# A change to a kernel

A Trainium2 kernel in raw Bass. Each change is traced through the code before it is run; then its result is given, and at the end why.

## The inputs

The reference program's inputs, by name, type and shape:

~~~text
x: float32 [256, 1024]
src: int32 [8192]
dst: int32 [8192]
L0_gnn_W_hh: float32 [2048, 1024]
L0_gnn_b_hh: float32 [1024]
L0_gnn_W_oo: float32 [2048, 1024]
L0_gnn_b_oo: float32 [1024]
L0_gnn_W_ho: float32 [2048, 1024]
L0_gnn_b_ho: float32 [1024]
L0_gnn_W_a: float32 [1024, 1]
L0_gnn_b_a: float32 [1]
L0_gnn_W_hn: float32 [2048, 1024]
L0_gnn_b_hn: float32 [1024]
L0_gnn_W_on: float32 [2048, 1024]
L0_gnn_b_on: float32 [1024]
L1_gnn_W: float32 [1024, 1024]
L1_gnn_a: float32 [1, 2048]
~~~

## The kernel

This version passes the check below. Parts that the changes do not touch are left out, as marked.

~~~python
from contextlib import ExitStack
import concourse.bass as bass
from concourse import mybir
P = 128
N = 256
D = 1024
E = 8192
NH = 64
E_HH, E_OO = 128, 640
E_ST = E_HH + E_OO
E_HO = E - E_ST
JH = E_HO // P
JS = JH // 2
JO = E_OO // P
Q = 64
NC = (N // Q) ** 2
U = 8
NL = 58
NM = 4
NT = NL + NM
LAG = 4
NR = 4
AHEAD = (18, 24, 36, 42)
MLAG = 6
POOL_LOWS = (20, 34, 38, 44, 50)
NG = 3
KC = D // P
NS = 4
NB = 4
SLOPE, EPS_L1, EPS_LN = 0.1, 1e-5, 1e-5
BIG = 3.0e38
# ... lines 32 to 36 left out
ALU = mybir.AluOpType
ACT = mybir.ActivationFunctionType
AX = mybir.AxisListType.X
def gnn_two_layers(nc, x, src, dst, W_hh, b_hh, W_oo, b_oo, W_ho, b_ho, W_a, b_a, W_hn, b_hn, W_on, b_on,
                   L1_W, L1_a, out):
    ctx = ExitStack()
    with ctx:
        def sb(name, shape, dt=F32, stack=ctx):
            return stack.enter_context(nc.sbuf_tensor(name, shape, dt))
        def sem(name):
            return ctx.enter_context(nc.semaphore(name))
# ... lines 48 to 85 left out
        rest = sb("rest", [P, 1 + JO])
        before_oh = ExitStack()
        tile_oh = sb("tile_oh", [P, JS, NT], BF16, before_oh)
        before_oh.close()
        before_shift = ExitStack()
        oh_dist = sb("oh_dist", [P, 2, 2, 2 * P], BF16, before_shift)
        before_shift.close()
        shift_f = sb("shift_f", [P, 2 * P])
        shift = sb("shift", [P, 2 * P], F32R)
        before_pick = ExitStack()
        pick_f = sb("pick_f", [Q, 2 * P], F32, before_pick)
        pick = sb("pick", [Q, 2 * P], F32R, before_pick)
        before_pick.close()
        oh = sb("oh", [P, 2, 2, 2 * P], F32R)
        before_ends = ExitStack()
        cum = sb("cum", [P, NC, JH], F32, before_ends)
        before_ends.close()
        sc = sb("sc", [P, U, 3, Q])
        junk = sb("junk", [P, D], BF16)
        small = sb("small", [P, 64])
        dots, dot_parts = (small[:, k:k + 4].rearrange("p (h k) -> p h k", h=2) for k in (34, 38))
        y_sums, less_mean, squares, rstd = (small[:, k:k + 4] for k in (46, 50, 54, 58))
        slopes = small[:, 14:16]
        eps_ln = sb("eps_ln", [P, 1])
        warm = sb("warm", [P, 2])
        deviations = sb("deviations", [P, 2])
        ba_bc = sb("ba_bc", [P, 1])
# ... lines 113 to 116 left out
        S_log = sb("S_log", [P, 3, 2, N])
        S_cnt = sb("S_cnt", [P, 3, 2, N])
# ... lines 119 to 134 left out
        hh_x = sb("hh_x", [P, 2, KC, P], F32, before_halves)
# ... lines 136 to 173 left out
        mixed_row = sb("mixed_row", [P, D], F32, regions)
# ... lines 175 to 177 left out
        PT = sb("PT", [P, 2, N], F32, last)
# ... lines 179 to 181 left out
        x1 = sb("x1", [P, 2, D], F32, last)
        h1 = sb("h1", [P, 2, D], F32, last)
        y1 = sb("y1", [P, 2, D], F32, last)
        y2 = sb("y2", [P, 2, D], F32, last)
        bn_parts = sb("bn_parts", [Q, 2, D], F32R, last)
        last.close()
        bn_rows = y2[0:Q]
        hi_apart = [hi_2[:], hi_3[:], hi_45[:, 1, :], hi_45[:, 0, :], hi_01[:, 0, :], hi_01[:, 1, :]]
        hi_early = [hi_2[:], hi_3[:], hi_w[:], oh[:].rearrange("p a b c -> p (a b c)")]
        soft = junk[:].bitcast(F32)
        mixed_rows = [b_ho_bc[:], bias_bc[:, 1, :], bias_bc[:, 0, :], mixed_row[:]]
        mixed_src = [behind_hi_01[:, 0:N], S_log[:, 2, 0, :], S_log[:, 2, 1, :], S_cnt[:, 2, 0, :]]
        tab_dram = [nc.dram_tensor(f"table{k}_scratch", [N, D], F32, kind="Internal").ap() for k in range(2)]
        ho_dram = [nc.dram_tensor(f"ho_table{k}_scratch", [N, D], F32, kind="Internal").ap() for k in range(2)]
        key_dram = nc.dram_tensor("key_rows_scratch", [2, NL, P], U8, kind="Internal").ap()
        ps = ctx.enter_context(nc.psum_tensor("ps", [P, 4096], F32))
        G0, G1 = ps[:, 0:2048], ps[:, 2048:4096]
        def flat(T, a=0, b=KC):
            return T[:, a:b, :].rearrange("p c n -> p (c n)")
        def row_of(t):
            return rows[:, t - 1, :] if t <= NR else last_rows[:]
        def bank(b):
            return ps[:, b * 512:(b + 1) * 512]
        def sums_place(t):
            return (1, 2, 1)[t] if t < NG else 1 + (t + 2) % NG
        def tile_sums(t):
            return ps[:, sums_place(t) * D:(sums_place(t) + 1) * D]
# ... lines 209 to 211 left out
        indices_in = sem("indices_in")
        x_rows_in = sem("x_rows_in")
        tabs_out = [sem(f"tabs_out{k}") for k in range(2)]
        sources_in = [sem(f"sources_in{t}") for t in range(JO)]
        rows_in = [sem(f"rows_in{t}") for t in range(JO)]
        ho_out = [sem(f"ho_out{k}") for k in range(3)]
        mixed_src_in = [sem(f"mixed_src_in{k}") for k in range(NM)]
        mixed_in = [sem(f"mixed_in{k}") for k in range(NM)]
        mixed_oh_made = sem("mixed_oh_made")
        mixed_reduced = sem("mixed_reduced")
        mixed_made = sem("mixed_made")
        mixed_scattered = sem("mixed_scattered")
        eps_made = sem("eps_made")
        ident_made = sem("ident_made")
        st_dist_made = sem("st_dist_made")
        st_oh_made = sem("st_oh_made")
        consts_in = sem("consts_in")
        biases_in = sem("biases_in")
        w_in = [sem(f"w_in{i}") for i in range(NS)]
        hi_made = sem("hi_made")
        lo_made = sem("lo_made")
        lo_pool = sem("lo_pool")
        chunk_used = sem("chunk_used")
        pool_done = sem("pool_done")
        dve_done = sem("dve_done")
        setup_done = sem("setup_done")
        pe_step = sem("pe_step")
        act_step = sem("act_step")
        dve_step = sem("dve_step")
# ... lines 241 to 270 left out
        END = {"ooA": 8, "ooB": 16, "hoA": 30, "hh": 40, "hoB": 48, "hn": 76, "upd": 80, "h1": 88}
        UX = END["hoB"] + 2 * NB + 2
        def by_pool(n):
            return END["hoB"] <= n < UX
        def split(n):
            return chunks[n][0] != "hh"
        def late(n):
            return n >= END["upd"]
        def apart(n):
            return END["hoB"] + NB <= n < UX or END["upd"] <= n < END["upd"] + 4
        def hi_count(n):
            return sum(split(m) for m in range(n + 1))
        def in_ring(n):
            return [m for m in range(n + 1) if split(m) and not apart(m)]
        def ring(n):
            return (len(in_ring(n)) - 1) % NB
        def halves(n):
            in_place = lo_in_raw[:, n // 2 % NS, n % 2, :]
            if late(n):
                return (hi_early[n - END["upd"]] if apart(n) else W_hi[:, ring(n), :]), in_place
            if apart(n):
                return hi_apart[n - END["hoB"] - NB], in_place
            return W_hi[:, ring(n), :], W_lo[:, ring(n), :]
        def lo_count(n, pool):
            return sum(split(m) and by_pool(m) == pool for m in range(n + 1))
        PE_STAGES = ["xT0a", "xT0b", "xT1", "totals", "x_rowsT", "perm0", "perm1", "keysT", "hoB_0", "hoB_1", "PT", "zT0", "zT1", "q1", "shift0", "shift1",
                     "x1T0a", "x1T0b", "x1T1", "h_0", "h_1", "albc", "sums", "hp0", "hp1", "hp2"]
        ACT_STAGES = ["xT0a", "xT0b", "xT1", "hh_x", "ooB_out", "C_hh", "C_oo", "A_rows0", "A_rows1", "L_oo", "L_hh", "B_rows0", "B_rows1", "counts", "parts", "soft0", "soft1", "zT0", "both0", "zT1",
                      "both1", "q0_low", "q1_low", "sd0", "x1T0a", "sd1", "x1T0b", "x1T1", "h1_0", "h1_1a",
                      "exp0", "exp1", "h1_1", "h_exp0", "h_relu0", "h_exp1", "h_relu1", "h_exp2", "h_relu2", "sd2", "sd3", "out3"]
        DVE_STAGES = ["xT0a", "xT0b", "xT1", "tot", "totals", "columns", "ooA_out", "placed0", "placed1", "keys", "key_u8", "hoA_b",
                      "hoA_lo", "means", "hoB_lo0", "hoB_lo", "maxima", "P", "PT", "zT0", "parts",
                      "zT1", "mean0", "x1_0a", "x1T0a", "x1_0b", "mean1", "x1_1", "x1T0b", "x1T1", "dots0", "dots1a", "al", "dots1",
                      "ET0", "ET1", "row_sums", "mean2", "mean3", "out0", "scale3", "out1"]
        def pe_at(s):
            return PE_STAGES.index(s) + 1
        def act_at(s):
            return ACT_STAGES.index(s) + 1
        def dve_at(s):
            return DVE_STAGES.index(s) + 1
        block = ctx.enter_context(nc.Block())
        @block.sync
        def _(sp):
            def x_half(k):
                own = slice(k * D // 2, (k + 1) * D // 2)
                sp.dma_start(x_nat[:, :, own], x[:, own].rearrange("(h p) d -> p h d", p=P)).then_inc(x_in[k], 16)
            x_half(0)
            for n, (name, W, k) in enumerate(stream):
# ... lines 319 to 333 left out
                if n == NS - 1:
                    sp.dma_start(bias_bc[:, 1, :], b_oo.partition_broadcast(P)).then_inc(biases_in, 16)
                    sp.dma_start(wa_bc[:], W_a.rearrange("d o -> (d o)").partition_broadcast(P)).then_inc(consts_in, 16)
                    sp.dma_start(ba_bc[:], b_a.partition_broadcast(P)).then_inc(consts_in, 16)
                    for to, b in ((bias_bc[:, 0, :], b_hh), (b_ho_bc[:], b_ho)):
                        sp.dma_start(to, b.partition_broadcast(P)).then_inc(biases_in, 16)
# ... lines 340 to 345 left out
        def _(pool):
            mine = [0]
            def link(ins):
                mine[0] += 1
                ins.then_inc(pool_done, 1)
                pool.wait_ge(pool_done, mine[0])
            ga = nc.gpsimd
            exact = dict(allow_small_or_imprecise_dtypes=True)
            ga.memset(eps_ln[:], EPS_LN).then_inc(eps_made, 1)
            link(ga.memset(ident[:], 0.0))
            ga.affine_select(out=ident[:], in_=ident[:], compare_op=ALU.not_equal, fill=1.0, base=0, pattern=[[-1, P]],
                             channel_multiplier=1).then_inc(ident_made, 1)
            ga.iota(irow[:], pattern=[[1, N + 1]], base=0, channel_multiplier=0, **exact).then_inc(pool_done, 1)
            ga.memset(gate[:], 1.0).then_inc(pool_done, 1)
            ga.memset(tri[:], 1.0).then_inc(pool_done, 1)
            ga.memset(ones_b[:], 1.0).then_inc(pool_done, 1)
            ga.memset(ones_f[:], 1.0).then_inc(pool_done, 1)
            ga.memset(zero_b[:], 0.0).then_inc(pool_done, 1)
            pool.wait_ge(pool_done, 7)
            mine[0] = 7
# ... lines 366 to 370 left out
            link(ga.tensor_scalar(pcol[:, 1:2], pcol[:, 0:1], -1.0, None, ALU.mult))
            ga.nop().then_inc(setup_done, 1)
            pool.wait_ge(indices_in, 64)
            for k in range(2):
                pool.indirect_dma_start(x_rows[:, k, :], None, x, bass.IndirectOffsetOnAxis(st_col[:, k, 0:1], 0)) \
                    .then_inc(x_rows_in, 16)
            def lows(a, b):
                for n in range(a, b):
                    if by_pool(n):
                        pool.wait_ge(hi_made, hi_count(n))
                        hi, lo = halves(n)
                        ga.tensor_tensor(lo, W_raw[:, n // 2 % NS, n % 2, :], hi.bitcast(F32), ALU.subtract) \
                          .then_inc(lo_pool, 1)
            def fetch_sources(t):
                pool.indirect_dma_start(row_of(t), None, tab_dram[0], bass.IndirectOffsetOnAxis(st_col[:, 0, t:t + 1], 0)) \
                    .then_inc(sources_in[t - 1], 16)
            def add_targets(t):
                pool.wait_ge(sources_in[t - 1], 16)
                pool.indirect_dma_start(row_of(t), None, tab_dram[1], bass.IndirectOffsetOnAxis(st_col[:, 1, t:t + 1], 0),
                                        compute_op=ALU.add).then_inc(rows_in[t - 1], 16)
# ... lines 391 to 396 left out
            def ends(t):
                if t >= U:
                    pool.wait_ge(scattered, 1 + JO + t + 2 - U)
                pair = sc[:, t % U:t % U + 2, 0:2, :]
                link(ga.tensor_tensor(pair, irow[:, 1:Q + 1].unsqueeze(1).unsqueeze(1).broadcast_to([P, 2, 2, Q]),
                                      keys[:, t:t + 2, 0:2].unsqueeze(3).broadcast_to([P, 2, 2, Q]), ALU.subtract))
                ga.tensor_scalar(pair, pair, 0.0, None, ALU.is_equal).then_inc(ends_made, 1)
            def fetch_mixed(r):
                pool.indirect_dma_start(mixed_rows[r], None, ho_dram[0],
                                        bass.IndirectOffsetOnAxis(mixed_idx[:, 0, r:r + 1], 0)) \
                    .then_inc(mixed_src_in[r], 16)
            def add_mixed(r):
                pool.wait_ge(mixed_src_in[r], 16)
                pool.indirect_dma_start(mixed_rows[r], None, ho_dram[1],
                                        bass.IndirectOffsetOnAxis(mixed_idx[:, 1, r:r + 1], 0), compute_op=ALU.add) \
                    .then_inc(mixed_in[r], 16)
            def mixed_onehots(r):
                ga.tensor_scalar(mixed_dst[:, r, :, 0, :], irow[:, 1:N + 1].rearrange("p (q n) -> p q n", n=Q),
                                 mixed_key[:, 1, r:r + 1], None, ALU.is_equal)
                ga.tensor_scalar(mixed_src[r], irow[:, 1:N + 1], mixed_key[:, 0, r:r + 1], None, ALU.is_equal) \
                  .then_inc(mixed_oh_made, 1)
# ... lines 418 to 426 left out
            for q in range(2):
                for i, part in enumerate((xT_hi, xT_lo) if q == 0 else (xT_lo, xT_hi)):
                    ga.tensor_copy(x_both[:, :, q, i, :], part[:, :, q * Q:(q + 1) * Q]).then_inc(both_made, 1)
            pool.wait_ge(dve_step, dve_at("hoA_b"))
            pool.wait_ge(ho_out[0], 16)
# ... lines 432 to 435 left out
            pool.wait_ge(scattered, 1 + JO)
            pool.wait_ge(dve_step, dve_at("means"))
            for r in range(NM):
                mixed_onehots(r)
# ... lines 440 to 450 left out
                if t in POOL_LOWS:
                    n = END["hoB"] + POOL_LOWS.index(t)
                    lows(n, n + 1)
            behind = END["hoB"] + len(POOL_LOWS)
            lows(behind, behind + 1)
            pool.wait_ge(gathered, NL)
            link(ga.memset(pick_f[:], 0.0))
            for r in (0, Q // 2):
                link(ga.memset(pick_f[r:r + 1, Q:Q + P], 1.0))
            link(ga.memset(shift_f[0:Q, :], 0.0))
            link(ga.tensor_copy(shift_f[0:Q, Q:P], ident[0:Q, 0:Q]))
            ga.nop().then_inc(pick_made, 1)
            lows(behind + 1, UX)
            pool.wait_ge(biases_in, 112)
            ga.tensor_scalar(bias_bc[:, 1, :], bias_bc[:, 1, :], -1.0, None, ALU.mult).then_inc(less_target, 1)
            pool.wait_ge(pe_step, pe_at("x1T1"))
            ga.tensor_scalar(x1[:], x1[:], -1.0, None, ALU.add).then_inc(x1_less_one, 1)
        @block.scalar
        def _(act):
            sa = nc.scalar
            for k, v in enumerate((src, dst)):
                act.dma_start(edges[:, k, :], v[E_ST:E].rearrange("(p j) -> p j", p=P)).then_inc(edges_in, 16)
            for k, v in enumerate((src, dst)):
                act.dma_start(st_col[:, k, 0:1], v[0:E_HH].rearrange("(p j) -> p j", p=P)).then_inc(indices_in, 16)
                act.dma_start(st_col[:, k, 1:], v[E_HH:E_ST].rearrange("(p j) -> p j", p=P)).then_inc(indices_in, 16)
            act.wait_ge(eps_made, 1)
            sa.copy(warm[:, 0:1], eps_ln[:])
            def high(n):
                if n == 0:
                    act.wait_ge(first_in, 16)
                else:
                    act.wait_ge(w_in[n // 2 % NS], 16 * (n // 2 // NS + 1))
                if len(in_ring(n)) > NB and not apart(n):
                    act.wait_ge(chunk_used, in_ring(n)[-1 - NB] + 1)
                sa.copy(halves(n)[0], W_raw[:, n // 2 % NS, n % 2, :]).then_inc(hi_made, 1)
            def highs(a, b):
                for n in range(a + NB, min(b + NB, len(chunks))):
                    high(n)
            def x_high(a, b, name):
                act.wait_ge(pe_step, pe_at(name))
                sa.copy(flat(xT_hi, a, b), G0[:, a * N:b * N]).then_inc(act_step, 1)
            def places(k):
                own = slice(k * Q, (k + 1) * Q)
                sa.copy(place_no[:, own, :], irow[:, own].unsqueeze(2).broadcast_to([P, Q, JS])).then_inc(places_made, 1)
            def static_distances(a, b):
                for t in range(a, b):
                    for k in range(2):
                        sa.activation(st_oh[:, k, t, :], irow[:, 0:N], ACT.Abs, bias=st_colf[:, k, t:t + 1], scale=-1.0) \
                          .then_inc(st_dist_made, 1)
            def static_onehots(k):
                act.wait_ge(st_dist_made, 2 * (1 + JO))
                sa.activation(st_oh[:, k, :, :], st_oh[:, k, :, :], ACT.Relu, bias=1.0, scale=-1.0).then_inc(st_oh_made, 1)
# ... lines 503 to 515 left out
            act.wait_ge(pe_step, pe_at("x_rowsT"))
            sa.copy(hh_x[:].rearrange("p k c n -> p (k c n)"), G0).then_inc(act_step, 1)
            high(10)
            high(11)
# ... lines 520 to 534 left out
            act.wait_ge(chunk_used, END["ooB"])
            sa.copy(tabs[:, 1, :, :].rearrange("p h d -> p (h d)"), G0).then_inc(act_step, 1)
            act.wait_ge(act_step, act_at("ooB_out"))
            act.dma_start(tab_dram[1].rearrange("(h p) d -> p h d", p=P), tabs[:, 1, :, :]).then_inc(tabs_out[1], 16)
            for n in (24, 25, 28, 29):
                high(n)
            def take(T, kind, b):
                sa.copy(T[:, kind, :, :].rearrange("p h n -> p (h n)"), bank(b)).then_inc(act_step, 1)
            act.wait_ge(counted, 1)
            take(S_cnt, 0, 2)
            act.wait_ge(counted, 2)
            take(S_cnt, 1, 3)
            def table_high(tab, acc, a, b, f=0, width=D):
                for q in range(a, b):
                    r = (q % 2) * Q
                    sa.copy(tab[0:Q, q, f:f + width], acc[r:r + Q, (q // 2) * D + f:(q // 2) * D + f + width]) \
                        .then_inc(quarter_hi, 1)
# ... lines 552 to 554 left out
            table_high(A_tab, G1, 0, 4)
            act.wait_ge(dve_step, dve_at("hoA_lo"))
            for h in range(2):
                sa.copy(rows[:, h, :], G1[:, h * D:(h + 1) * D]).then_inc(act_step, 1)
            act.wait_ge(act_step, act_at("A_rows1"))
            act.dma_start(ho_dram[0].rearrange("(h p) d -> p h d", p=P), rows[:, 0:2, :]).then_inc(ho_out[0], 16)
            for n in range(END["hh"], END["hh"] + NB + 2):
# ... lines 562 to 568 left out
            def distance(j):
                sa.activation(oh_dist[:, j % 2, :, :], key_rows[:, :, 2 * j * P:2 * (j + 1) * P], ACT.Abs,
                              bias=pcol[:, 1:2]).then_inc(dist_made, 1)
            def onehot(j):
                act.wait_ge(dist_made, j + 1)
                if j >= 2:
                    act.wait_ge(gathered, 2 * j - 2)
                sa.activation(oh[:, j % 2, :, :], oh_dist[:, j % 2, :, :], ACT.Relu, bias=1.0, scale=-1.0) \
                  .then_inc(oh_made, 1)
            def scale_ends(t):
                act.wait_ge(ends_made, t // 2 + 1)
                act.wait_ge(reduced, t + 1)
                sa.activation(sc[:, t % U, 2, :], sc[:, t % U, 1, :], ACT.Copy, scale=keys[:, t, 2:3]) \
                  .then_inc(scaled, 1)
# ... lines 583 to 588 left out
            def target_rows(h):
                to = mixed_rows[2 + h]
                sa.copy(to, G1[:, h * D:(h + 1) * D]).then_inc(act_step, 1)
                act.wait_ge(act_step, act_at(f"B_rows{h}"))
                act.dma_start(ho_dram[1][h * P:(h + 1) * P, :], to).then_inc(ho_out[1 + h], 16)
            def mixed_ends(r):
                act.wait_ge(mixed_oh_made, r + 1)
                act.wait_ge(mixed_reduced, r + 1)
                sa.activation(mixed_dst[:, r, :, 1, :], mixed_dst[:, r, :, 0, :], ACT.Copy, scale=mixed_logit[:, r:r + 1]) \
                  .then_inc(mixed_made, 1)
# ... lines 599 to 602 left out
            table_high(B_tab, G1, 2, 4, 0, D // 2)
            act.wait_ge(dve_step, dve_at("hoB_lo0"))
            target_rows(0)
            act.wait_ge(chunk_used, END["hoB"])
            table_high(B_tab, G1, 2, 4, D // 2, D // 2)
            act.wait_ge(dve_step, dve_at("hoB_lo"))
            target_rows(1)
            rows_free = {5: 1, 6: 2, 7: 3}
# ... lines 611 to 622 left out
                    scale_ends(2 * j - 4)
                    scale_ends(2 * j - 3)
                for r in range(NM):
                    if (AHEAD[r] + 4) // 2 == j:
                        mixed_ends(r)
            for t in range(NL - 4, NL):
                scale_ends(t)
            high(UX - 1)
            act.wait_ge(gathered, NL)
            for k, b in enumerate((b_hn, b_on)):
                act.dma_start(bn_rows[:, k, :], b.partition_broadcast(Q)).then_inc(biases_in, 16)
            act.wait_ge(scattered, 1 + JO + NL)
            for q in range(2):
                ins = sa.copy(S_cnt[q * Q:(q + 1) * Q, 2, :, :],
                              G0[0:Q, 0:D].rearrange("p (h q n) -> p q h n", h=2, n=N)[:, q, :, :])
            ins.then_inc(act_step, 1)
            act.wait_ge(pick_made, 1)
            sa.copy(pick[:], pick_f[:])
            sa.copy(shift[0:Q, :], shift_f[0:Q, :])
            act.wait_ge(biases_in, 80)
            sa.copy(bn_parts[:], bn_rows).then_inc(act_step, 1)
            high(UX)
            high(UX + 1)
            act.wait_ge(dve_step, dve_at("maxima"))
            for h in range(2):
                sa.activation(S_log[:, :, h, :], S_log[:, :, h, :], ACT.Exp, bias=small[:, h:h + 1]) \
                    .then_inc(act_step, 1)
            high(UX + 2)
            high(UX + 3)
            for s in range(2):
                act.wait_ge(pe_step, pe_at(f"zT{s}"))
                sa.copy(flat(zT_hi, 4 * s, 4 * s + 4), G0[:, 0:D]).then_inc(act_step, 1)
                act.wait_ge(act_step, act_at(f"zT{s}"))
                for q in range(2):
                    ins = sa.copy(z_both[:, 4 * s:4 * s + 4, q, q, :],
                                  zT_hi[:, 4 * s:4 * s + 4, q * Q:(q + 1) * Q])
                ins.then_inc(act_step, 1)
                highs(UX + 2 * s, UX + 2 * s + 2)
            act.wait_ge(chunk_used, UX)
            for k in range(2):
                act.dma_start(bias_bc[:, k, :], L1_a[0, k * D:(k + 1) * D].partition_broadcast(P)) \
                   .then_inc(biases_in, 16)
            def warm_up(func, to):
                sa.activation(warm[:, to:to + 1], eps_ln[:, 0:1], func)
            warm_up(ACT.Sqrt, 0)
            highs(UX + 4, END["upd"] - NB)
            def deviation(h, waste):
                sa.activation(waste, y1[:, h, :], ACT.Square, bias=less_mean[:, h:h + 1], accum_out=squares[:, h:h + 1]) \
                    .then_inc(squared, 1)
            def root(a, b, nth):
                act.wait_ge(squared, nth)
                sa.activation(deviations[:, a:b], squares[:, a:b], ACT.Sqrt, bias=eps_ln[:, 0:1], scale=1.0 / D) \
                    .then_inc(act_step, 1)
            def x1_high(h, a, b, stage_of):
                act.wait_ge(pe_step, pe_at(stage_of))
                sa.copy(xT_hi[:, a:b, h * P:(h + 1) * P],
                        G0[:, h * D + a * P:h * D + b * P].rearrange("p (c n) -> p c n", n=P)).then_inc(act_step, 1)
            act.wait_ge(chunk_used, END["hn"])
            sa.copy(bn_parts[:, 0, :], G0[Q:P, D:2 * D]).then_inc(act_step, 1)
            high(END["upd"])
            act.wait_ge(pe_step, pe_at("q1"))
            sa.copy(bn_parts[:, 1, :], G1[0:Q, 0:D]).then_inc(act_step, 1)
            high(END["upd"] + 1)
            high(END["upd"] + 2)
# ... lines 687 to 701 left out
            def h_copy(h, a, b):
                sa.copy(h1[:, h, a:b], G1[:, h * D + a:h * D + b]).then_inc(act_step, 1)
            def powers(h):
                sa.activation(PT[:, h, :], G0[:, 0:N], ACT.Exp, bias=dots[:, h, 1:2], scale=-1.0)
                sa.activation(y2[:, 1, h * N:(h + 1) * N], G0[:, 0:N], ACT.Exp, bias=slopes[:, h:h + 1], scale=-SLOPE) \
                    .then_inc(act_step, 1)
# ... lines 708 to 716 left out
            def positive(h, a, b):
                sa.activation(y1[:, h, a:b], G1[:, h * D + a:h * D + b], ACT.Relu).then_inc(act_step, 1)
            def exponential(h, a, b):
                sa.activation(y2[:, h, a:b], G1[:, h * D + a:h * D + b], ACT.Exp, scale=small[:, 6 + h:7 + h]) \
                    .then_inc(act_step, 1)
# ... lines 722 to 737 left out
            sa.activation(y2[:, 1, 512:D], y1[:, 1, 512:D], ACT.Identity, bias=small[:, 10:11], scale=rstd[:, 1:2]) \
                .then_inc(act_step, 1)
            act.wait_ge(act_step, act_at("out3"))
            act.dma_start(out[P:N, 512:D], y2[:, 1, 512:D]).then_inc(out_in, 16)
        @block.vector
        def _(dve):
            v = nc.vector
            mine = [0]
            def link(ins):
                mine[0] += 1
                ins.then_inc(dve_done, 1)
                dve.wait_ge(dve_done, mine[0])
            said = [0]
            def stage(name):
                assert DVE_STAGES[said[0]] == name, name
                said[0] += 1
                v.nop().then_inc(dve_step, 1)
            def low(n):
                if not by_pool(n):
                    dve.wait_ge(hi_made, hi_count(n))
                    hi, lo = halves(n)
                    v.tensor_tensor(lo, W_raw[:, n // 2 % NS, n % 2, :], hi.bitcast(F32), ALU.subtract).then_inc(lo_made, 1)
            def lows(a, b):
                for n in range(a, b):
                    low(n)
            def x_low(a, b, name):
                dve.wait_ge(act_step, act_at(name))
                link(v.tensor_tensor(flat(xT_lo, a, b), G0[:, a * N:b * N], flat(xT_hi, a, b).bitcast(F32),
                                     ALU.subtract))
                stage(name)
            def tiles_of(s):
                cols = slice(s * JS, (s + 1) * JS)
                link(v.tensor_tensor(tile_oh[:], slot_b[:, 0, cols].unsqueeze(2).broadcast_to([P, JS, NT]),
                                     irow[:, 0:NT].unsqueeze(1).broadcast_to([P, JS, NT]), ALU.is_equal))
            def tile_values(s, k):
                cols = slice(s * JS, (s + 1) * JS)
                link(v.tensor_tensor(tile_val[:, :, k, :], tile_oh[:],
                                     val[:, k, cols].unsqueeze(2).broadcast_to([P, JS, NT]), ALU.mult))
            def positions_of(s):
                cols = slice(s * JS, (s + 1) * JS)
                link(v.tensor_tensor(pos_oh[:], slot_b[:, 1, cols].unsqueeze(1).broadcast_to([P, P, JS]),
                                     place_no[:], ALU.is_equal))
                stage(f"placed{s}")
            def table_out(h):
                link(v.tensor_tensor(tabs[:, 0, h, :], G1[:, h * D:(h + 1) * D], bias_bc[:, 1, :], ALU.add))
# ... lines 783 to 878 left out
            def oo_logit(t):
                dve.wait_ge(rows_in[t - 1], 16)
                link(v.scalar_tensor_tensor(junk[:], row_of(t), 0.0, wa_bc[:], ALU.max, ALU.mult,
                                            accum_out=st_logit[:, t:t + 1]))
            def hh_logit():
                acc = G0[:, 0:D]
                dve.wait_ge(chunk_used, END["hh"])
                link(v.tensor_tensor(acc, acc, bias_bc[:, 0, :], ALU.add))
                link(v.scalar_tensor_tensor(junk[:], acc, 0.0, wa_bc[:], ALU.max, ALU.mult,
                                            accum_out=st_logit[:, 0:1]))
            def split_logits(a, b):
                link(v.tensor_copy(part_b[:, 0, a:b], st_logit[:, a:b]))
                link(v.tensor_copy(part_f[:, 0, a:b], part_b[:, 0, a:b]))
                link(v.tensor_tensor(rest[:, a:b], st_logit[:, a:b], part_f[:, 0, a:b], ALU.subtract))
                link(v.tensor_copy(part_b[:, 1, a:b], rest[:, a:b]))
                link(v.tensor_copy(part_f[:, 1, a:b], part_b[:, 1, a:b]))
                link(v.tensor_tensor(part_f[:, 2, a:b], rest[:, a:b], part_f[:, 1, a:b], ALU.subtract))
            def static_operands(t, nth):
                if nth >= 2:
                    dve.wait_ge(scattered, nth - 1)
                for r in range(3):
                    ins = v.tensor_scalar(st_scr[:, nth % 2, r, :], st_oh[:, 0, t, :], part_f[:, r, t:t + 1], None,
                                          ALU.mult)
                link(ins)
                v.nop().then_inc(st_made, 1)
            shares = [T[:, 2, :, :].rearrange("p h n -> p (h n)") for T in (S_cnt, S_log)]
            def static_shares(kind):
                link(v.tensor_scalar(soft, S_cnt[:, kind, :, :].rearrange("p h n -> p (h n)"), 1.0, None, ALU.max))
                link(v.reciprocal(shares[kind], soft))
            def static_means(kind):
                Cf, Lf = (T[:, kind, :, :].rearrange("p h n -> p (h n)") for T in (S_cnt, S_log))
                link(v.tensor_scalar(soft, Cf, 0.0, -BIG, ALU.is_equal, ALU.mult))
                link(v.tensor_tensor(Lf, Lf, shares[kind], ALU.mult))
                link(v.scalar_tensor_tensor(Lf, Lf, ba_bc[:, 0:1], soft, ALU.add, ALU.add))
            def mean_logits(kind):
                Cf, Lf = (T[:, kind, :, :].rearrange("p h n -> p (h n)") for T in (S_cnt, S_log))
                link(v.tensor_scalar(soft, Cf, 1.0, None, ALU.max))
                link(v.reciprocal(soft, soft))
                link(v.tensor_tensor(Lf, Lf, soft, ALU.mult))
                link(v.tensor_scalar(soft, Cf, 0.0, -BIG, ALU.is_equal, ALU.mult))
                link(v.scalar_tensor_tensor(Lf, Lf, ba_bc[:, 0:1], soft, ALU.add, ALU.add))
            def add_bias(acc, bias):
                for h in range(2):
                    link(v.tensor_tensor(acc[:, h * D:(h + 1) * D], acc[:, h * D:(h + 1) * D], bias[:],
                                         ALU.add))
            def low_quarter(tab, acc, before, a, b, f=0, width=D):
                for i, q in enumerate(range(a, b)):
                    r = (q % 2) * Q
                    dve.wait_ge(quarter_hi, before + i + 1)
                    link(v.tensor_tensor(tab[Q:P, q, f:f + width], acc[r:r + Q, (q // 2) * D + f:(q // 2) * D + f + width],
                                         tab[0:Q, q, f:f + width].bitcast(F32), ALU.subtract))
            dve.wait_ge(pe_step, pe_at("perm1"))
            placed = bank(2)[:, 0:2 * NT].rearrange("p (k t) -> p k t", k=2)
# ... lines 932 to 945 left out
            low(29)
            dve.wait_ge(act_step, act_at("C_hh"))
            static_shares(0)
            dve.wait_ge(consts_in, 32)
# ... lines 950 to 959 left out
            static_operands(2, 1)
            dve.wait_ge(act_step, act_at("C_oo"))
            static_shares(1)
            lows(END["hh"], END["hh"] + 2)
# ... lines 964 to 972 left out
            for kind, sums in ((1, "L_oo"), (0, "L_hh")):
                dve.wait_ge(act_step, act_at(sums))
                static_means(kind)
            top = soft.rearrange("p (h n) -> p h n", h=2)
# ... lines 977 to 984 left out
            def reduce_tile(t):
                acc = tile_sums(t)
                dve.wait_ge(gathered, t + 1)
                v.scalar_tensor_tensor(acc, acc, 0.0, wa_bc[:], ALU.max, ALU.mult,
                                       accum_out=keys[:, t, 2:3]).then_inc(reduced, 1)
            def reduce_mixed(r):
                row = mixed_rows[r]
                dve.wait_ge(mixed_in[r], 16)
                v.scalar_tensor_tensor(row, row, 0.0, wa_bc[:], ALU.max, ALU.mult,
                                       accum_out=mixed_logit[:, r:r + 1]).then_inc(mixed_reduced, 1)
            for t in range(NL):
                if t in AHEAD:
                    reduce_mixed(AHEAD.index(t))
                reduce_tile(t)
            dve.wait_ge(scattered, 1 + JO + NL)
            for q in range(2):
                link(v.tensor_copy(S_log[q * Q:(q + 1) * Q, 2, :, :],
                                   G0[Q:P, 0:D].rearrange("p (h q n) -> p q h n", h=2, n=N)[:, q, :, :]))
            dve.wait_ge(act_step, act_at("counts"))
            mean_logits(2)
            link(v.tensor_reduce(small[:, 2:4], S_log[:, 2, :, :], AX, ALU.max))
            link(v.tensor_tensor(small[:, 2:4], small[:, 2:4], small[:, 44:46], ALU.max))
            link(v.tensor_scalar(small[:, 0:2], small[:, 2:4], -1.0, None, ALU.mult))
            stage("maxima")
            for h in range(2):
                dve.wait_ge(act_step, act_at(f"soft{h}"))
                link(v.tensor_tensor(S_log[:, :, h, :], S_log[:, :, h, :], S_cnt[:, :, h, :], ALU.mult))
                link(v.tensor_tensor(S_log[:, 0, h, :], S_log[:, 0, h, :], S_log[:, 1, h, :], ALU.add))
                link(v.scalar_tensor_tensor(S_log[:, 0, h, :], S_log[:, 0, h, :], 1.0, S_log[:, 2, h, :],
                                            ALU.mult, ALU.add, accum_out=small[:, 4 + h:5 + h]))
            link(v.tensor_scalar(small[:, 6:8], small[:, 4:6], 0.0, None, ALU.is_equal))
            link(v.tensor_tensor(small[:, 4:6], small[:, 4:6], small[:, 6:8], ALU.add))
# ... lines 1017 to 1019 left out
            stage("P")
            dve.wait_ge(pe_step, pe_at("PT"))
            link(v.tensor_copy(PT[:].rearrange("p h n -> p (h n)"), bank(0)))
            stage("PT")
            lows(UX, UX + NB)
            for s in range(2):
                dve.wait_ge(act_step, act_at(f"zT{s}"))
                own = (4 * s, 4 * s + 4)
                link(v.tensor_tensor(flat(zT_lo, *own), G0[:, 0:D], flat(zT_hi, *own).bitcast(F32), ALU.subtract))
                for q in range(2):
                    of = (slice(None), slice(*own), slice(q * Q, (q + 1) * Q))
                    link(v.tensor_copy(z_both[:, slice(*own), q, 1 - q, :], zT_lo[of]))
                dve.wait_ge(act_step, act_at(f"both{s}"))
                stage(f"zT{s}")
                lows(UX + NB + 2 * s, UX + NB + 2 * s + 2)
# ... lines 1035 to 1041 left out
            def residual(acc, rows_of, h):
                link(v.scalar_tensor_tensor(y1[rows_of, h, :], acc[rows_of, :], 0.0, x_nat[rows_of, h, :], ALU.max, ALU.add,
                                            accum_out=y_sums[rows_of, h:h + 1]))
            def mean(h, name):
                link(v.tensor_scalar(less_mean[:, h:h + 1], y_sums[:, h:h + 1], -1.0 / D, None, ALU.mult))
                stage(name)
            def inverse(a, b, name):
                dve.wait_ge(act_step, act_at(name))
                link(v.reciprocal(rstd[:, a:b], deviations[:, a:b]))
            def normalise(dest, part, h):
                link(v.tensor_scalar(dest, part, less_mean[:, h:h + 1], rstd[:, h:h + 1], ALU.add, ALU.mult))
            def x1_low(h, a, b, name):
                dve.wait_ge(act_step, act_at(name))
                own = slice(h * P, (h + 1) * P)
                link(v.tensor_tensor(xT_lo[:, a:b, own],
                                     G0[:, h * D + a * P:h * D + b * P].rearrange("p (c n) -> p c n", n=P),
                                     xT_hi[:, a:b, own].bitcast(F32), ALU.subtract))
                stage(name)
# ... lines 1060 to 1084 left out
            def dot(h, k, a, b, total):
                link(v.scalar_tensor_tensor(y1[:, h, a:b], G1[:, h * D + a:h * D + b], 1.0, bias_bc[:, k, a:b],
                                            ALU.mult, ALU.mult, accum_out=total))
            def source_dots(h):
                link(v.tensor_scalar(y2[:, 0, h * P:(h + 1) * P], ident[:], dots[:, h, 0:1], None, ALU.mult))
# ... lines 1090 to 1109 left out
            for h in range(2):
                dve.wait_ge(act_step, act_at(f"exp{h}"))
                link(v.tensor_tensor(PT[:, h, :], PT[:, h, :], y2[:, 1, h * N:(h + 1) * N], ALU.min))
                link(v.tensor_tensor(PT[:, h, :], PT[:, h, :], S_cnt[:, 0, h, :], ALU.mult))
# ... lines 1114 to 1119 left out
            def elu_and_add(h, a, b, exp, relu, total):
                own = slice(a, b)
                dve.wait_ge(act_step, act_at(exp))
                link(v.scalar_tensor_tensor(y2[:, h, own], y2[:, h, own], 1.0, x1[:, h, own], ALU.min, ALU.add))
                dve.wait_ge(act_step, act_at(relu))
                link(v.scalar_tensor_tensor(y1[:, h, own], y1[:, h, own], small[:, 6 + h:7 + h], y2[:, h, own],
                                            ALU.mult, ALU.add, accum_out=total))
# ... lines 1127 to 1142 left out
        def _(pe):
            mm = nc.tensor.matmul
            said = [0]
            def stage(ins, name):
                assert PE_STAGES[said[0]] == name, name
                said[0] += 1
                ins.then_inc(pe_step, 1)
            def split_chunk(n):
                pe.wait_ge(lo_pool if by_pool(n) else lo_made, lo_count(n, by_pool(n)))
                return halves(n)
            def dense(a, b, acc, hi, lo, blocks, first, end):
                for n in range(a, b):
                    W1, W0 = split_chunk(n)
                    for m in range(blocks):
                        for x_part, W_parts in ((hi, (W1, W0)), (lo, (W1,))):
                            for f in range(0, D, 512):
                                for W in W_parts:
                                    ins = mm(acc[:, m * D + f:m * D + f + 512], x_part(n - first, m), W[:, f:f + 512],
                                             start=(n == first and x_part is hi and W is W1),
                                             stop=(n == end - 1 and x_part is lo))
                    ins.then_inc(chunk_used, 1)
            def x_dense(a, b, acc, first=None, end=None):
                dense(a, b, acc, lambda c, m: xT_hi[:, c, m * P:(m + 1) * P],
                      lambda c, m: xT_lo[:, c, m * P:(m + 1) * P], 2, a if first is None else first,
                      b if end is None else end)
# ... lines 1168 to 1181 left out
            def open_bank(b):
                mm(bank(b), zero_b[0:1, 0:P], zero_b[0:1, :], start=True, stop=False, skip_group_check=True)
            def warm_clock(times):
                for _ in range(times):
                    mm(bank(7)[:, 0:P], ident[:], ident[:], start=True, stop=True, skip_group_check=True)
            def transpose_x(a, b, name):
                pe.wait_ge(x_in[a // 4], 16)
                for c in range(a, b):
                    for h in range(2):
                        ins = nc.tensor.transpose(G0[:, c * N + h * P:c * N + (h + 1) * P],
                                                  x_nat[:, h, c * P:(c + 1) * P], ident[:])
                stage(ins, name)
            def hh_dense(a, b):
                for n in range(a, b):
                    row = chunks[n][1]
                    pe.wait_ge(w_in[n // 2 % NS], 16 * (n // 2 // NS + 1))
                    for f in range(0, D, 512):
                        ins = mm(G0[:, f:f + 512], hh_x[:, row // KC, row % KC, :],
                                 W_raw[:, n // 2 % NS, n % 2, f:f + 512], start=(row == 0), stop=(row == 2 * KC - 1))
                    ins.then_inc(chunk_used, 1)
            def hoA_dense(a, b):
                for n in range(a, b):
                    x_dense(n, n + 1, G1, n - chunks[n][1], n - chunks[n][1] + KC)
            def perm(s):
                pe.wait_ge(dve_step, dve_at(f"placed{s}"))
                for j in range(JS):
                    ins = mm(bank(2)[:, 0:2 * NT], pos_oh[:, :, j], tile_val[:, j, :, :].rearrange("p k t -> p (k t)"),
                             start=(s == 0 and j == 0), stop=(s == 1 and j == JS - 1), skip_group_check=True)
                stage(ins, f"perm{s}")
            def count_static(kind, tiles, b):
                for t in tiles:
                    for h in range(2):
                        ins = mm(bank(b)[:, h * N:(h + 1) * N], st_oh[:, 1, t, h * P:(h + 1) * P], st_oh[:, 0, t, :],
                                 start=(t == tiles[0] and h == 0), stop=(t == tiles[-1]), skip_group_check=True)
                ins.then_inc(counted, 1)
            def scatter_static(t, nth):
                logits = bank(0 if t == 0 else 2)
                pe.wait_ge(st_made, nth + 1)
                for h in range(2):
                    for r in range(3):
                        ins = mm(logits[:, h * N:(h + 1) * N], st_oh[:, 1, t, h * P:(h + 1) * P], st_scr[:, nth % 2, r, :],
                                 start=(t <= 1 and h == 0 and r == 0), stop=(t in (0, JO) and r == 2), skip_group_check=True)
                ins.then_inc(scattered, 1)
# ... lines 1225 to 1229 left out
            transpose_x(4, KC, "xT1")
            pe.wait_ge(dve_step, dve_at("xT0a"))
            x_dense(0, 2, G1, 0, END["ooA"])
            pe.wait_ge(dve_step, dve_at("xT0b"))
            x_dense(2, 3, G1, 0, END["ooA"])
            pe.wait_ge(setup_done, 1)
# ... lines 1236 to 1246 left out
            x_dense(6, END["ooA"], G1, 0, END["ooA"])
            pe.wait_ge(act_step, act_at("hh_x"))
            x_dense(END["ooA"], END["ooB"], G0)
            pe.wait_ge(dve_step, dve_at("ooA_out"))
            hoA_dense(16, 18)
            pe.wait_ge(act_step, act_at("ooB_out"))
            perm(0)
            hh_dense(18, 20)
# ... lines 1255 to 1268 left out
            hh_dense(30, END["hh"])
            pe.wait_ge(dve_step, dve_at("hoA_lo"))
            pe.wait_ge(act_step, act_at("A_rows1"))
            hoB = (G1, END["hh"], END["hoB"])
# ... lines 1273 to 1287 left out
            def load(t):
                return nc.values_load_multi_w_load_instructions(
                    steer[0:1, t, :], engines=(mybir.EngineType.PE,), min_val=0, max_val=3 * D,
                    skip_runtime_bounds_check_because="columns by their making")[1]
# ... lines 1292 to 1306 left out
            def scatter_mixed(r):
                pe.wait_ge(mixed_made, r + 1)
                for q in range(N // Q):
                    ins = mm(G0[:, q * N:(q + 1) * N], mixed_dst[:, r, q, :, :].rearrange("p r n -> p (r n)"), mixed_src[r],
                             start=False, stop=False, skip_group_check=True)
                ins.then_inc(mixed_scattered, 1)
            def scatter(t, column):
                pe.wait_ge(scaled, t + 1)
                ins = mm(G0[:, bass.ds(column.with_bounds(min_val=0, max_val=15 * Q), Q)],
                         sc[:, t % U, 1:3, :].rearrange("p r n -> p (r n)"), sc[:, t % U, 0, :],
                         start=False, stop=False, skip_group_check=True)
                ins.then_inc(scattered, 1)
# ... lines 1319 to 1327 left out
            def add_lows(q):
                pe.wait_ge(act_step, act_at(f"q{q}_low"))
                for f in range(0, D, 512):
                    ins = mm(ps[:, (2 + 2 * q) * 512 + f:(3 + 2 * q) * 512 + f], shift[0:Q, (1 - q) * Q:(1 - q) * Q + P],
                             bn_parts[:, q, f:f + 512], start=False, stop=False, skip_group_check=True)
                stage(ins, f"shift{q}")
# ... lines 1334 to 1397 left out
            def transpose_x1(h, a, b, ready, name):
                pe.wait_ge(dve_step, dve_at(ready))
                for c in range(a, b):
                    ins = nc.tensor.transpose(G0[:, h * D + c * P:h * D + (c + 1) * P], x1[:, h, c * P:(c + 1) * P],
                                              ident[:])
                stage(ins, name)
            def keep_busy(times):
                for _ in range(times):
                    mm(bank(3), zT_hi[:, 0, 0:P], flat(zT_hi, 0, 2), start=True, stop=True, skip_group_check=True)
            def h_chunk(n, m, columns):
                W1, W0 = split_chunk(n)
                c = n - END["upd"]
                for part, Ws in ((xT_hi, (W1, W0)), (xT_lo, (W1,))):
                    for f in columns:
                        for W in Ws:
                            ins = mm(G1[:, m * D + f:m * D + f + 512], part[:, c, m * P:(m + 1) * P], W[:, f:f + 512],
                                     start=(c == 0 and part is xT_hi and W is W1), stop=(c == KC - 1 and part is xT_lo))
                return ins
# ... lines 1416 to 1440 left out
            def hp(hs, n, hd):
                return mm(G1[:, hs * D + n * 512:hs * D + (n + 1) * 512], PT[:, hd, hs * P:(hs + 1) * P],
                          h1[:, hd, n * 512:(n + 1) * 512], start=(hd == 0), stop=(hd == 1))
# ... lines 1444 to 1459 left out
_INS = ['x', 'src', 'dst', 'L0_gnn_W_hh', 'L0_gnn_b_hh', 'L0_gnn_W_oo', 'L0_gnn_b_oo', 'L0_gnn_W_ho', 'L0_gnn_b_ho',
        'L0_gnn_W_a', 'L0_gnn_b_a', 'L0_gnn_W_hn', 'L0_gnn_b_hn', 'L0_gnn_W_on', 'L0_gnn_b_on', 'L1_gnn_W', 'L1_gnn_a']
def kernel(**inputs):
# ... lines 1463 to 1468 left out
    for name in _INS:
        a = _np.ascontiguousarray(inputs[name])
        arrays[f"in_{name}_dram"] = a
        args.append(nc.dram_tensor(f"in_{name}_dram", a.shape, _mybir.dt.from_np(a.dtype), kind="ExternalInput").ap())
    args.append(nc.dram_tensor("out_0_dram", (N, D), F32, kind="ExternalOutput").ap())
# ... lines 1474 to 1477 left out
~~~

## The check

Each version is built for the chip and then run in the instruction-level simulator with its race detector on. The run must end, and the outputs must be finite and agree with the reference within bounds. A version can fail by a data race, a semaphore race, a deadlock, NaN or inf, wrong values, a read of memory that it has not written, or a refusal by the build. The simulator fills memory that was never written with NaN and refuses most reads of bytes that still belong to an earlier tile.

## Change 1, to the kernel above

~~~diff
--- before.py
+++ after.py
@@ -95,6 +95,7 @@
         before_pick = ExitStack()
         pick_f = sb("pick_f", [Q, 2 * P], F32, before_pick)
         pick = sb("pick", [Q, 2 * P], F32R, before_pick)
+        absent = sb("absent", [P, 2 * N], F32, before_pick)
         before_pick.close()
         oh = sb("oh", [P, 2, 2, 2 * P], F32R)
         before_ends = ExitStack()
@@ -221,6 +222,7 @@
         mixed_reduced = sem("mixed_reduced")
         mixed_made = sem("mixed_made")
         mixed_scattered = sem("mixed_scattered")
+        masked = sem("masked")
         eps_made = sem("eps_made")
         ident_made = sem("ident_made")
         st_dist_made = sem("st_dist_made")
@@ -295,11 +297,11 @@
             return sum(split(m) and by_pool(m) == pool for m in range(n + 1))
         PE_STAGES = ["xT0a", "xT0b", "xT1", "totals", "x_rowsT", "perm0", "perm1", "keysT", "hoB_0", "hoB_1", "PT", "zT0", "zT1", "q1", "shift0", "shift1",
                      "x1T0a", "x1T0b", "x1T1", "h_0", "h_1", "albc", "sums", "hp0", "hp1", "hp2"]
-        ACT_STAGES = ["xT0a", "xT0b", "xT1", "hh_x", "ooB_out", "C_hh", "C_oo", "A_rows0", "A_rows1", "L_oo", "L_hh", "B_rows0", "B_rows1", "counts", "parts", "soft0", "soft1", "zT0", "both0", "zT1",
+        ACT_STAGES = ["xT0a", "xT0b", "xT1", "hh_x", "ooB_out", "C_hh", "C_oo", "A_rows0", "A_rows1", "L_oo", "L_hh", "B_rows0", "B_rows1", "logits", "counts", "parts", "soft0", "soft1", "zT0", "both0", "zT1",
                       "both1", "q0_low", "q1_low", "sd0", "x1T0a", "sd1", "x1T0b", "x1T1", "h1_0", "h1_1a",
                       "exp0", "exp1", "h1_1", "h_exp0", "h_relu0", "h_exp1", "h_relu1", "h_exp2", "h_relu2", "sd2", "sd3", "out3"]
         DVE_STAGES = ["xT0a", "xT0b", "xT1", "tot", "totals", "columns", "ooA_out", "placed0", "placed1", "keys", "key_u8", "hoA_b",
-                      "hoA_lo", "means", "hoB_lo0", "hoB_lo", "maxima", "P", "PT", "zT0", "parts",
+                      "hoA_lo", "means", "hoB_lo0", "hoB_lo", "some", "maxima", "P", "PT", "zT0", "parts",
                       "zT1", "mean0", "x1_0a", "x1T0a", "x1_0b", "mean1", "x1_1", "x1T0b", "x1T1", "dots0", "dots1a", "al", "dots1",
                       "ET0", "ET1", "row_sums", "mean2", "mean3", "out0", "scale3", "out1"]
         def pe_at(s):
@@ -460,7 +462,11 @@
             link(ga.memset(shift_f[0:Q, :], 0.0))
             link(ga.tensor_copy(shift_f[0:Q, Q:P], ident[0:Q, 0:Q]))
             ga.nop().then_inc(pick_made, 1)
-            lows(behind + 1, UX)
+            lows(behind + 1, behind + 2)
+            pool.wait_ge(act_step, act_at("counts"))
+            ga.tensor_scalar(absent[:], S_cnt[:, 2, :, :].rearrange("p h n -> p (h n)"), 0.0, -BIG, ALU.is_equal, ALU.mult) \
+              .then_inc(masked, 1)
+            lows(behind + 2, UX)
             pool.wait_ge(biases_in, 112)
             ga.tensor_scalar(bias_bc[:, 1, :], bias_bc[:, 1, :], -1.0, None, ALU.mult).then_inc(less_target, 1)
             pool.wait_ge(pe_step, pe_at("x1T1"))
@@ -632,10 +638,14 @@
             for k, b in enumerate((b_hn, b_on)):
                 act.dma_start(bn_rows[:, k, :], b.partition_broadcast(Q)).then_inc(biases_in, 16)
             act.wait_ge(scattered, 1 + JO + NL)
-            for q in range(2):
-                ins = sa.copy(S_cnt[q * Q:(q + 1) * Q, 2, :, :],
-                              G0[0:Q, 0:D].rearrange("p (h q n) -> p q h n", h=2, n=N)[:, q, :, :])
-            ins.then_inc(act_step, 1)
+            def take_sums(T, of):
+                for q in range(2):
+                    ins = sa.copy(T[q * Q:(q + 1) * Q, 2, :, :],
+                                  G0[of, 0:D].rearrange("p (h q n) -> p q h n", h=2, n=N)[:, q, :, :])
+                ins.then_inc(act_step, 1)
+            take_sums(S_log, slice(Q, P))
+            act.wait_ge(dve_step, dve_at("some"))
+            take_sums(S_cnt, slice(0, Q))
             act.wait_ge(pick_made, 1)
             sa.copy(pick[:], pick_f[:])
             sa.copy(shift[0:Q, :], shift_f[0:Q, :])
@@ -910,13 +920,6 @@
                 link(v.tensor_scalar(soft, Cf, 0.0, -BIG, ALU.is_equal, ALU.mult))
                 link(v.tensor_tensor(Lf, Lf, shares[kind], ALU.mult))
                 link(v.scalar_tensor_tensor(Lf, Lf, ba_bc[:, 0:1], soft, ALU.add, ALU.add))
-            def mean_logits(kind):
-                Cf, Lf = (T[:, kind, :, :].rearrange("p h n -> p (h n)") for T in (S_cnt, S_log))
-                link(v.tensor_scalar(soft, Cf, 1.0, None, ALU.max))
-                link(v.reciprocal(soft, soft))
-                link(v.tensor_tensor(Lf, Lf, soft, ALU.mult))
-                link(v.tensor_scalar(soft, Cf, 0.0, -BIG, ALU.is_equal, ALU.mult))
-                link(v.scalar_tensor_tensor(Lf, Lf, ba_bc[:, 0:1], soft, ALU.add, ALU.add))
             def add_bias(acc, bias):
                 for h in range(2):
                     link(v.tensor_tensor(acc[:, h * D:(h + 1) * D], acc[:, h * D:(h + 1) * D], bias[:],
@@ -997,11 +1000,17 @@
                     reduce_mixed(AHEAD.index(t))
                 reduce_tile(t)
             dve.wait_ge(scattered, 1 + JO + NL)
+            some = soft.rearrange("p (h n) -> p h n", h=2)
             for q in range(2):
-                link(v.tensor_copy(S_log[q * Q:(q + 1) * Q, 2, :, :],
-                                   G0[Q:P, 0:D].rearrange("p (h q n) -> p q h n", h=2, n=N)[:, q, :, :]))
-            dve.wait_ge(act_step, act_at("counts"))
-            mean_logits(2)
+                link(v.tensor_scalar(some[q * Q:(q + 1) * Q, :, :],
+                                     G0[0:Q, 0:D].rearrange("p (h q n) -> p q h n", h=2, n=N)[:, q, :, :], 1.0, None, ALU.max))
+            stage("some")
+            link(v.reciprocal(soft, soft))
+            last_logits = S_log[:, 2, :, :].rearrange("p h n -> p (h n)")
+            dve.wait_ge(act_step, act_at("logits"))
+            link(v.tensor_tensor(last_logits, last_logits, soft, ALU.mult))
+            dve.wait_ge(masked, 1)
+            link(v.scalar_tensor_tensor(last_logits, last_logits, ba_bc[:, 0:1], absent[:], ALU.add, ALU.add))
             link(v.tensor_reduce(small[:, 2:4], S_log[:, 2, :, :], AX, ALU.max))
             link(v.tensor_tensor(small[:, 2:4], small[:, 2:4], small[:, 44:46], ALU.max))
             link(v.tensor_scalar(small[:, 0:2], small[:, 2:4], -1.0, None, ALU.mult))
~~~

### Trace

1. The hunks, in order.
   - SBUF: `absent`, `[P, 2 * N]` F32, joins the `before_pick` stack, beside `pick_f` and `pick` and below `oh`.
   - Semaphore `masked` is added.
   - `ACT_STAGES` gains "logits" before "counts"; `DVE_STAGES` gains "some" before "maxima".
   - Pool: `lows(behind + 1, UX)` is cut in two, with a wait for "counts" and a `tensor_scalar` from `S_cnt[:, 2]` to `absent` in between.
   - ACT: `take_sums` copies PSUM partitions 64 to 127 into `S_log[:, 2]`, waits for "some", then copies partitions 0 to 63 into `S_cnt[:, 2]`.
   - DVE: `mean_logits` goes. The new tail works from PSUM counts into `soft`, from `S_log[:, 2]`, and from `absent`.

2. Where does `absent` lie? `pick_f` and `pick` take 2*128*4 = 1024 bytes each on a partition, and `absent` takes 512*4 = 2048, so the stack spans 4096. After `before_pick.close()`, `oh` of `[P, 2, 2, 2 * P]` takes 2*2*256*4 = 4096 bytes from the same start. The stack ends exactly where `oh` ends, so `absent` is `oh[:, 1]`, all of it. It does not reach `sc` or `cum`, and SBUF does not grow.

3. Is `oh` dead when Pool writes `absent`? ACT writes `oh` in `onehot`, and PE reads it in the gathers. Before `memset(pick_f[:])` Pool has `pool.wait_ge(gathered, NL)`, and the new write comes later on Pool. The gather matmuls are in left-out lines, but the same wait guards `pick_f`. The Trainium skill's TensorE page says that matmuls complete in program order, so the last count covers the earlier reads.

4. Who overwrites `absent` next? `hi_early[3]` is `oh` flattened, used by chunk `END["upd"] + 3` = 83, whose `high` comes after `high(END["upd"] + 2)`. ACT has passed `act.wait_ge(dve_step, dve_at("maxima"))` long before. DVE reads `absent` in a linked instruction ahead of `stage("maxima")`, so the read is finished. That overlap is ordered.

5. Stage numbers. ACT's printed order is `target_rows(1)` ("B_rows1"), `take_sums(S_log, ...)` ("logits"), `take_sums(S_cnt, ...)` ("counts"), and the `bn_parts` copy ("parts"). Each `take_sums` increments once, on the second copy. This matches the list, where the names stand at 13, 14, 15 and 16. On DVE, "some" follows "hoB_lo" and precedes "maxima", as `stage` asserts. Later stages move through `index`, so no literal goes stale.

6. Could the three engines wait in a ring? DVE's "some" needs only `scattered` at 1 + JO + NL = 64. ACT's "logits" needs the same count. ACT's "counts" needs "some". Pool's `masked` needs "counts". DVE's last two waits need "logits" and `masked`. No edge goes back: ACT waits for "maxima" only after "counts" and "parts".

7. Could the delayed lows stop "counts"? `behind` is 48 + 5 = 53 and `UX` is 48 + 8 + 2 = 58. Chunk 53 is lowered before the gather wait, 54 before the new wait, and 55, 56 and 57 after it. ACT has issued `high(UX - 1)`, that is `high(57)`, before its own `gathered` wait. Chunk 57's pair is 28, slot 0, last held by pair 24 (chunks 48 and 49), whose lows run at t = 20 and 34. So "counts" does not hang on lows 55 to 57 through ACT. It would if PE took chunk 55 or later before its last scatter; that PE order is in left-out lines and is not guessed at. The hn and on accumulators, `G0[Q:P, D:2*D]` and `G1[0:Q, 0:D]`, occupy the `tile_sums` columns, so hn and on follow the gathers at least.

8. PSUM sharing. ACT reads `G0[Q:P, 0:D]`, quadrants 2 and 3 of banks 0 and 1, while DVE reads `G0[0:Q, 0:D]`, quadrants 0 and 1. The PSUM page of the Trainium skill says that two engines on different quadrants of one bank do not collide. ACT turns to partitions 0 to 63 only after "some", and that nop follows `link`, which waits for completion of both `tensor_scalar`s. The two engines never meet in a quadrant.

9. Does PE reuse banks 0 and 1 too early? "PT" lands in `bank(0)` and is computed from the DVE result at stage "P". By then DVE has waited for "logits" and for `masked`, which follows "counts", so both ACT reads are done. The precise PE wait is not printed.

10. Who else holds `S_log[:, 2]` when ACT now writes it? `mixed_src` uses both its halves, written by Pool and read by `scatter_mixed`; `shares[1]` is the same bytes, used by DVE in `static_means`. ACT has waited for `scattered` 64, the wait DVE used for the same write, and `S_cnt[:, 2, 0, :]`, also a `mixed_src`, already rested on it from ACT. Pool wrote the one-hots after "means", which follows the static reads, and ACT saw `mixed_oh_made` for each.

11. Shapes and values. `some[q * Q:(q + 1) * Q]` is 64 by 2 by 256; the source, 1024 columns as `(h q n)` with h = 2 and n = 256, gives q = 2, and one q leaves 64 by 2 by 256. Each instruction has one PSUM input, and fp32 goes out. The 64-to-0 partition shift occurs on ACT in `table_high`. `soft` is 512 floats in `junk`, all 128 partitions filled by q = 0 and 1 before `reciprocal`. The arithmetic is the old one: sum times 1/max(count, 1), then plus `ba_bc`, then plus -BIG where the count is 0. A zero count gives a reciprocal of 1, so no inf.

12. The removed `counts` wait on DVE. DVE no longer reads `S_cnt[:, 2]` itself in the tail. Its next read is the product after `act_at("soft0")`, which is later than "counts". `last_logits` is touched after "logits". Each DVE write is linked, so same-engine reads are safe despite the pipeline hazard that the skill's VectorE page warns of.

13. Pool legality. `tensor_scalar` reads and writes SBUF only, fp32, 128 by 512, a two-op form of instructions Pool already runs. Each Q7 core reads `S_cnt` on its own partitions, written by ACT and awaited. `masked` has one increment and one wait at 1. Nothing races.

14. Weighing. No fault was found in the printed lines. The riskiest new access is Pool's write of `absent` over `oh[:, 1]`, closed by `pool.wait_ge(gathered, NL)` before it and by "maxima" after the read. The residual doubt is unseen PE order around chunks 55 to 57 and the last scatters. The forecast is a pass.

Verdict before the run: it passes the check (chance of passing: 88 in 100).

### Result

The version passed the check.

## Why change 1 passed

A near version failed with a data race:

~~~text
RaceCondition: Single-core race (core 0)
WRITE(bn_parts) without proper synchronization with prior op WRITE(mixed_row) which is Pool instruction #125, but this WRITE is only synchronized with Pool instructions through #123.
Prior Instruction I-426 :  PL TensorScalarPtr wait:S[act_step]>=15 out=[dt.float32@mixed_row_set:[[1024, 128], [1, 512]]] in=[dt.float32@S_cnt_set+1024:[[1536, 128], [1, 512]], 0, -300000000000000000000000000000000000000] op0=AluOpType.is_equal reverse0=False op1=AluOpType.mult reverse1=False apply_transpose=False is_tensor_scalar_addr=False is_scalar_tensor_tensor=False is_tensor_tensor_scan=False negate_second_output=False  update:S[masked]++1
[cut]
~~~

From that version to this one:

~~~diff
--- before.py
+++ after.py
@@ -96,4 +96,5 @@
         pick_f = sb("pick_f", [Q, 2 * P], F32, before_pick)
         pick = sb("pick", [Q, 2 * P], F32R, before_pick)
+        absent = sb("absent", [P, 2 * N], F32, before_pick)
         before_pick.close()
         oh = sb("oh", [P, 2, 2, 2 * P], F32R)
@@ -192,5 +193,4 @@
         mixed_rows = [b_ho_bc[:], bias_bc[:, 1, :], bias_bc[:, 0, :], mixed_row[:]]
         mixed_src = [behind_hi_01[:, 0:N], S_log[:, 2, 0, :], S_log[:, 2, 1, :], S_cnt[:, 2, 0, :]]
-        absent = mixed_row[:, 0:2 * N]
         tab_dram = [nc.dram_tensor(f"table{k}_scratch", [N, D], F32, kind="Internal").ap() for k in range(2)]
         ho_dram = [nc.dram_tensor(f"ho_table{k}_scratch", [N, D], F32, kind="Internal").ap() for k in range(2)]
@@ -465,5 +465,5 @@
             lows(behind + 1, behind + 2)
             pool.wait_ge(act_step, act_at("counts"))
-            ga.tensor_scalar(absent, S_cnt[:, 2, :, :].rearrange("p h n -> p (h n)"), 0.0, -BIG, ALU.is_equal, ALU.mult) \
+            ga.tensor_scalar(absent[:], S_cnt[:, 2, :, :].rearrange("p h n -> p (h n)"), 0.0, -BIG, ALU.is_equal, ALU.mult) \
               .then_inc(masked, 1)
             lows(behind + 2, UX)
@@ -1011,5 +1011,5 @@
             link(v.tensor_tensor(last_logits, last_logits, soft, ALU.mult))
             dve.wait_ge(masked, 1)
-            link(v.scalar_tensor_tensor(last_logits, last_logits, ba_bc[:, 0:1], absent, ALU.add, ALU.add))
+            link(v.scalar_tensor_tensor(last_logits, last_logits, ba_bc[:, 0:1], absent[:], ALU.add, ALU.add))
             link(v.tensor_reduce(small[:, 2:4], S_log[:, 2, :, :], AX, ALU.max))
             link(v.tensor_tensor(small[:, 2:4], small[:, 2:4], small[:, 44:46], ALU.max))
~~~

The easiest place to break is where `absent` lives, because Pool fills it late, after "counts", while ACT moves on to other buffers. Here it takes the last 2048 bytes of the 4096 that `oh` later names, that is `oh[:, 1]`. `pool.wait_ge(gathered, NL)` keeps Pool off until the gathers that read `oh` are done. DVE's linked read precedes `stage("maxima")`, and in the printed lines `oh` comes back after that wait only as `hi_early[3]`, for chunk 83, whose `high` call is in left-out lines.

The near version placed it in `mixed_row[:, 0:2 * N]`. There the message names both writes: Pool #125, the masking `tensor_scalar` that waits `act_step` >= 15 ("counts"), and a later write of `bn_parts`, which shares bytes with `mixed_row` and which only ACT writes in the printed lines. ACT was synchronized with Pool only through #123, likely the linked `tensor_copy` into `shift_f` just ahead of the `pick_made` nop, since one low and the mask follow it. ACT's `sa.copy(bn_parts[:], bn_rows)` comes with no wait on `masked`. The rule, from the message and the code: a buffer's next writer must be ordered after the helper's write. With `absent` in `oh`, no Pool write after `pick_made` touches `mixed_row` in the printed lines.

The trace in hindsight. The forecast was right. Steps 3 and 4 decided it: the wait before the Pool write and the "maxima" wait before the next owner. Recounted: `absent` is 2048 bytes, stages "logits", "counts" and "parts" are 14, 15 and 16 (the near message's 15 agrees), `scattered` ends at 64, and chunk 57 sits in slot 0. Step 4 took the place of chunk 83's `high` from left-out lines, step 7 left PE's order around chunks 55 to 57 open, step 9 an unprinted PE wait, and step 10 the order of `scatter_mixed`. The pass settles these for the simulator; a chip run is not run.

To carry over. When work moves to another engine through a scratch buffer overlaid on other tensors, find the buffer's next writer on every engine and check that its waits cover the helper's write, not merely an earlier instruction on the helper's queue.
